# A change to a kernel

A Trainium2 kernel in Tile for eight cores. Each change is traced through the code before it is run; then its result is given, and at the end why.

## The inputs

From the reference program:

~~~python
kernel_name = 'mk_seq_preln_d1_jaxref_r4_9e9750'
~~~

The reference program's inputs, by name, type and shape, before any split over the cores:

~~~text
L0_attn_X: bfloat16 [2, 2048, 256]
L0_attn_Wq: bfloat16 [256, 256]
L0_attn_Wv: bfloat16 [256, 256]
L0_attn_q_norm_w: bfloat16 [16, 16]
L0_attn_v_norm_w: bfloat16 [16, 16]
L0_ffn_Wg: bfloat16 [256, 32]
L0_ffn_W1: bfloat16 [32, 256, 128]
L0_ffn_W2: bfloat16 [32, 128, 256]
L0_ffn_W3: bfloat16 [32, 256, 128]
L0_ffn_Ws1: bfloat16 [256, 256]
L0_ffn_Ws2: bfloat16 [256, 256]
L0_ffn_Ws3: bfloat16 [256, 256]
~~~

## The kernel

This version passes the check below.

~~~python
import contextlib
import numpy as np
import ml_dtypes
import concourse.bass as bass
import concourse.tile as tile
from concourse import mybir
from concourse.libnrt import PhysicalAddress, get_dma_mask_from_physical, logical_to_physical_core_id
F32 = mybir.dt.float32
BF = mybir.dt.bfloat16
ACTF = mybir.ActivationFunctionType
ALU = mybir.AluOpType
AX = mybir.AxisListType
GROUPS = [list(range(8))]
E = 32
CAP = 2048.0
CJ = 32
def input_shard_spec():
    return {"L0_attn_X": ("core_a", ("core_b", "hbm"), None)}
def _consts():
    p = np.arange(128)
    ident = np.eye(128)
    causal = (p[:, None] <= p[None, :]).astype(np.float64)
    strict = (p[:, None] < p[None, :]).astype(np.float64)
    bd = (p[:, None] // 16 == p[None, :] // 16).astype(np.float64)
    ones = np.ones((128, 128))
    even = ((p // 16) % 2 == 0).astype(np.float64)[:, None]
    hsel = np.zeros((128, 32))
    hsel[p, p // 16] = 1.0
    hsel[p, 16 + 8 + p // 16] = 1.0
    a = np.concatenate([ident, bd, hsel, even, 1 - even], axis=1)
    b = np.concatenate([causal, strict, ones], axis=1)
    cm = np.zeros((8, 128, 16), np.float32)
    for me in range(8):
        for r in range(8):
            cm[me, :, r] = float(r < me and r // 4 == me // 4)
            cm[me, :, 8 + r] = float(r < me)
    return a.astype(ml_dtypes.bfloat16), b.astype(ml_dtypes.bfloat16), cm.reshape(8 * 128, 16)
def MASK(src, dst):
    return get_dma_mask_from_physical(src, dst)
def kernel(tc: tile.TileContext, ins: dict, outs: list) -> None:
    nc = tc.nc
    x_in = ins["L0_attn_X"]
    out_rows = outs[0][:, :, :].rearrange("b l d -> (b l) d")
    ca_np, cb_np, cm_np = _consts()
    ca_d = nc.inline_tensor(ca_np, name="ca_d")
    cb_d = nc.inline_tensor(cb_np, name="cb_d")
    cm_d = nc.inline_tensor(cm_np, name="cm_d")
    PE, ACT, DVE, POOL, SP = (mybir.EngineType.PE, mybir.EngineType.Activation, mybir.EngineType.DVE,
                              mybir.EngineType.Pool, mybir.EngineType.SP)
    with contextlib.ExitStack() as st:
        big = st.enter_context(tc.sbuf_pool(name="big", bufs=1))
        wk = st.enter_context(tc.sbuf_pool(name="wk", bufs=3))
        ps = st.enter_context(tc.psum_pool(name="ps", bufs=4))
        def pw(shape, dt=F32):
            return ps.tile(shape, dt, name="w", tag="w", bufs=4)
        def pyt(shape, dt=F32):
            return ps.tile(shape, dt, name="y", tag="y", bufs=2)
        nc.scalar.preload_act_table_set("natural_log_exp_and_others")
        x = big.tile([128, 4, 256], BF, name="x")
        xr = x_in[0, :, :].rearrange("(t p) d -> p t d", p=128)
        for h in range(2):
            nc.sync.dma_start(out=x[:, 2 * h:2 * h + 2, :], in_=xr[:, 2 * h:2 * h + 2, :])
        ca = big.tile([128, ca_np.shape[1]], BF, name="ca")
        cb = big.tile([128, cb_np.shape[1]], BF, name="cb")
        wq = big.tile([128, 2, 256], BF, name="wq")
        wv = big.tile([128, 2, 256], BF, name="wv")
        qwc = big.tile([128, 2], BF, name="qwc")
        vwb = big.tile([128, 256], BF, name="vwb")
        cm = big.tile([128, 16], F32, name="cm")
        wg = big.tile([128, 2, E], BF, name="wg")
        ws1 = big.tile([128, 2, 256], BF, name="ws1")
        ws3 = big.tile([128, 2, 256], BF, name="ws3")
        ws2 = big.tile([128, 2, 256], BF, name="ws2")
        nc.scalar.dma_start(out=ca[:], in_=ca_d[:, :])
        nc.sync.dma_start(out=wv[:], in_=ins["L0_attn_Wv"][:, :].rearrange("(c p) d -> p c d", p=128))
        nc.scalar.dma_start(out=vwb[:], in_=ins["L0_attn_v_norm_w"][:, :].flatten().partition_broadcast(128))
        nc.scalar.dma_start(out=qwc[:], in_=ins["L0_attn_q_norm_w"][:, :].flatten().rearrange("(c p) -> p c", p=128))
        nc.sync.dma_start(out=wq[:], in_=ins["L0_attn_Wq"][:, :].rearrange("(c p) d -> p c d", p=128))
        pid = nc.sync.partition_id()
        nc.sync.dma_start(out=cm[:], in_=cm_d[bass.ds(pid * 128, 128), :])
        NU = 4
        wts = [big.tile([128, 3, 8, 256], BF, name=f"wts{u}") for u in range(NU)]
        def load_weights(u, k):
            es = slice(8 * u, 8 * u + 8)
            if k < 2:
                nc.sync.dma_start(out=wts[u][:, k, :, :].rearrange("p e (c h) -> p e c h", c=2),
                                  in_=ins["L0_ffn_W" + "13"[k]][es, :, :].rearrange("e (p c) h -> p e c h", c=2))
            else:
                nc.sync.dma_start(out=wts[u][:, 2, :, :], in_=ins["L0_ffn_W2"][es, :, :].rearrange("e p d -> p e d"))
        wload = [(u, k) for u in range(NU) for k in range(3)]
        EARLY = 4
        for (u, k) in wload[:EARLY]:
            load_weights(u, k)
            if (u, k) == (0, 0):
                nc.sync.dma_start(out=cb[:], in_=cb_d[:, :])
        def load_rest():
            nc.sync.dma_start(out=wg[:], in_=ins["L0_ffn_Wg"][:, :].rearrange("(p c) e -> p c e", c=2))
            nc.sync.dma_start(out=ws1[:], in_=ins["L0_ffn_Ws1"][:, :].rearrange("(p c) h -> p c h", c=2))
            nc.sync.dma_start(out=ws3[:], in_=ins["L0_ffn_Ws3"][:, :].rearrange("(p c) h -> p c h", c=2))
            nc.sync.dma_start(out=ws2[:], in_=ins["L0_ffn_Ws2"][:, :].rearrange("(c p) d -> p c d", p=128))
            for (u, k) in wload[EARLY:]:
                load_weights(u, k)
        ident = ca[:, 0:128]
        bd = ca[:, 128:256]
        hsel = [ca[:, 256 + 16 * c:272 + 16 * c] for c in range(2)]
        even = ca[:, 288:289]
        odd = ca[:, 289:290]
        causal = cb[:, 0:128]
        strict = cb[:, 128:256]
        ones = cb[:, 256:384]
        st.enter_context(tc.manual_schedule(engines={PE, ACT, DVE, POOL, SP}))
        every = big.tile([128, 8, 32], BF, name="every")
        coll1 = tc.collective(replica_groups=GROUPS, shared_outs=[every[:]], sems=1)
        cc1 = coll1.__enter__()
        zer = big.tile([128, 512], BF, name="zer")
        nc.vector.memset(zer[:], 0.0)
        eps = big.tile([128, 2], F32, name="eps")
        nc.vector.memset(eps[:, 0:1], 1e-5)
        nc.vector.memset(eps[:, 1:2], 1e-8)
        pwm = pw([128, 512])
        for _ in range(9):
            nc.tensor.matmul(pwm[:], lhsT=zer[:, 0:128], rhs=zer[:], start=True, stop=True)
        iota = big.tile([128, 4, CJ, 8], BF, name="iota")
        nc.gpsimd.iota(iota[:], pattern=[[0, 4], [1, CJ], [0, 8]], base=1, channel_multiplier=0,
                       allow_small_or_imprecise_dtypes=True)
        vwq = big.tile([128, 2, 128], BF, name="vwq")
        qeo = big.tile([128, 2, 2], F32, name="qeo")
        cmI = big.tile([128, 8, 128], BF, name="cmI")
        nc.gpsimd.tensor_tensor(out=qeo[:, :, 0], in0=qwc[:], in1=even.to_broadcast([128, 2]), op=ALU.mult)
        nc.gpsimd.tensor_tensor(out=qeo[:, :, 1], in0=qwc[:], in1=odd.to_broadcast([128, 2]), op=ALU.mult)
        stats = big.tile([128, 2, 4, 6], F32, name="stats")
        mv = big.tile([128, 2, 4, 2], F32, name="mv")
        rs = big.tile([128, 2, 4], F32, name="rs")
        nb = big.tile([128, 2, 4], F32, name="nb")
        def ln_stats(i, src, t):
            nc.vector.bn_stats(out=stats[:, i, t, :], in_=src[:, t, :])
            nc.vector.bn_aggr(out=mv[:, i, t, :], in_=stats[:, i, t, :])
        def rsqrt(dst, src, e, scale=1.0):
            nc.scalar.activation(out=dst, in_=src, func=ACTF.Ln, bias=eps[:, e:e + 1], scale=scale)
            nc.scalar.activation(out=dst, in_=dst, func=ACTF.Exp, scale=-0.5)
        def ln_rstd(i, hf):
            hs = slice(2 * hf, 2 * hf + 2)
            rsqrt(rs[:, i, hs], mv[:, i, hs, 1], 0)
        def ln_apply(i, src, dst, t, eng):
            if eng == "v":
                nc.vector.tensor_scalar(out=dst[:, t, :], in0=src[:, t, :], scalar1=mv[:, i, t, 0:1],
                                        scalar2=rs[:, i, t:t + 1], op0=ALU.subtract, op1=ALU.mult)
            else:
                nc.vector.scalar_tensor_tensor(out=nb[:, i, t:t + 1], in0=mv[:, i, t, 0:1], scalar=-1.0,
                                               in1=rs[:, i, t:t + 1], op0=ALU.mult, op1=ALU.mult)
                nc.scalar.activation(out=dst[:, t, :], in_=src[:, t, :], func=ACTF.Identity,
                                     scale=rs[:, i, t:t + 1], bias=nb[:, i, t:t + 1])
        def cp(eng, out, in_):
            if eng == "v":
                return nc.vector.tensor_copy(out=out, in_=in_)
            return nc.scalar.copy(out=out, in_=in_)
        xn = big.tile([128, 4, 256], BF, name="xn")
        wvT = big.tile([128, 2, 256], BF, name="wvT")
        wvs = big.tile([128, 2, 256], BF, name="wvs")
        wqT = big.tile([128, 2, 256], BF, name="wqT")
        xnT = big.tile([128, 2, 512], BF, name="xnT")
        qT = big.tile([128, 2, 512], BF, name="qT")
        sqT = big.tile([128, 2, 512], BF, name="sqT")
        kT = [big.tile([128, 2, 512], BF, name=f"kT{i}") for i in range(2)]
        vn = big.tile([128, 4, 256], BF, name="vn")
        rv = big.tile([128, 2, 32], F32, name="rv")
        rmsq = big.tile([128, 4, 16], F32, name="rmsq")
        rq = big.tile([128, 4, 16], F32, name="rq")
        xr = big.tile([128, 4, 256], BF, name="xr")
        Lb = [None] + [big.tile([128, 2, 128], BF, name=f"Lb{t}") for t in range(1, 4)]
        Sbd = big.tile([128, 2, 128], BF, name="Sbd")
        mine = big.tile([128, 32], BF, name="mine")
        x1 = big.tile([128, 4, 256], F32, name="x1")
        xf = big.tile([128, 4, 256], BF, name="xf")
        xfT = big.tile([128, 2, 512], BF, name="xfT")
        def flip_weight(w, wT):
            pt = pw([128, 2, 256], BF)
            for c in range(2):
                for o in range(2):
                    nc.tensor.transpose(pt[:, c, o * 128:(o + 1) * 128], w[:, o, c * 128:(c + 1) * 128], ident)
            nc.scalar.copy(out=wT[:], in_=pt[:])
        def transposes(src, hf, strided):
            pt = pw([128, 2, 256], BF)
            for c in range(2):
                for tt in range(2):
                    t = 2 * hf + tt
                    sl = src[:, t, c::2] if strided else src[:, t, c * 128:(c + 1) * 128]
                    nc.tensor.transpose(pt[:, c, tt * 128:(tt + 1) * 128], sl, ident)
            return pt
        def projT(wT, hf, alloc):
            p = alloc([128, 2, 256])
            for c in range(2):
                for k in range(2):
                    nc.tensor.matmul(p[:, c, :], lhsT=wT[:, k, c * 128:(c + 1) * 128],
                                     rhs=xnT[:, k, hf * 256:(hf + 1) * 256], start=(k == 0), stop=(k == 1))
            return p
        def pot(shape, dt=F32):
            return ps.tile(shape, dt, name="o", tag="o", bufs=2)
        for t in (0, 1):
            ln_stats(0, x, t)
        ln_rstd(0, 0)
        nc.vector.bn_stats(out=stats[:, 0, 2, :], in_=x[:, 2, :])
        nc.vector.bn_stats(out=stats[:, 0, 3, :], in_=x[:, 3, :])
        ln_apply(0, x, xn, 0, "v")
        ln_apply(0, x, xn, 1, "v")
        for t in (2, 3):
            nc.vector.bn_aggr(out=mv[:, 0, t, :], in_=stats[:, 0, t, :])
        ln_rstd(0, 1)
        flip_weight(wv, wvT)
        nc.gpsimd.tensor_tensor(out=wvs[:], in0=wvT[:], in1=vwb[:].unsqueeze(1).to_broadcast([128, 2, 256]),
                                op=ALU.mult)
        pt = transposes(xn, 0, False)
        cp("v", xnT[:, :, 0:256], pt[:])
        ln_apply(0, x, xn, 2, "v")
        ln_apply(0, x, xn, 3, "v")
        pt = transposes(xn, 1, False)
        cp("v", xnT[:, :, 256:512], pt[:])
        flip_weight(wq, wqT)
        for c in range(2):
            nc.gpsimd.tensor_tensor(out=vwq[:, c, :], in0=bd, in1=qwc[:, c:c + 1].to_broadcast([128, 128]), op=ALU.mult)
        nc.gpsimd.tensor_tensor(out=cmI[:], in0=ident.unsqueeze(1).to_broadcast([128, 8, 128]),
                                in1=cm[:, 0:8].unsqueeze(2).to_broadcast([128, 8, 128]), op=ALU.mult)
        sqv, pv = [], []
        for hf in range(2):
            p = projT(wvT, hf, pw)
            sq = wk.tile([128, 2, 256], BF, name="sq")
            nc.scalar.activation(out=sq[:], in_=p[:], func=ACTF.Square)
            sqv.append(sq)
        for c in range(2):
            for i in range(2):
                nc.vector.tensor_scalar(out=kT[i][:, c, :], in0=xnT[:, c, :], scalar1=qeo[:, c, i:i + 1],
                                        scalar2=None, op0=ALU.mult)
        for hf in range(2):
            p = pw([128, 2, 256])
            for tt in range(2):
                t = 2 * hf + tt
                for c in range(2):
                    nc.tensor.matmul(p[:, tt, :], lhsT=xnT[:, c, t * 128:(t + 1) * 128], rhs=wvs[:, c, :],
                                     start=(c == 0), stop=(c == 1))
            pv.append(p)
            pss = pyt([128, 2, 16])
            for tt in range(2):
                for c in range(2):
                    nc.tensor.matmul(pss[:, tt, :], lhsT=sqv[hf][:, c, tt * 128:(tt + 1) * 128], rhs=hsel[c],
                                     start=(c == 0), stop=(c == 1), skip_group_check=True)
            rsqrt(rv[:, hf, :], pss[:].rearrange("p t h -> p (t h)"), 1, 1.0 / 16)
        pq = [projT(wqT, hf, pot) for hf in range(2)]
        for hf in range(2):
            nc.scalar.copy(out=qT[:, :, hf * 256:(hf + 1) * 256], in_=pq[hf][:])
        for hf in range(2):
            nc.vector.tensor_tensor(
                out=vn[:, 2 * hf:2 * hf + 2, :].rearrange("p t (h d) -> p (t h) d", d=16),
                in0=pv[hf][:].rearrange("p t (h d) -> p (t h) d", d=16),
                in1=rv[:, hf, :].unsqueeze(2).to_broadcast([128, 32, 16]), op=ALU.mult)
        def state(n, alloc):
            pS = alloc([128, 2, 128])
            for t in range(n):
                for c in range(2):
                    nc.tensor.matmul(pS[:, c, :], lhsT=xn[:, t, c * 128:(c + 1) * 128],
                                     rhs=vn[:, t, c * 128:(c + 1) * 128], start=(t == 0 and c == 0),
                                     stop=(t == n - 1), skip_group_check=True)
            return pS
        ats, pas = {}, {}
        KEEP_WARM = ()
        def scores(k):
            score_mm(k)
            raw_mask(k)
        def fill(n):
            pf = pw([128, 512])
            for _ in range(n):
                nc.tensor.matmul(pf[:], lhsT=zer[:, 0:128], rhs=zer[:], start=True, stop=True)
        def score_mm(k):
            tp, kk = divmod(k, 8)
            c, g = divmod(kk, 4)
            pa = pw([128, 4, 128])
            if k in KEEP_WARM:
                nc.tensor.matmul(pa[:], lhsT=zer[:, 0:128], rhs=zer[:], start=True, stop=True, skip_group_check=True)
            for j in range(4):
                t, par = tp * 2 + j // 2, j % 2
                nc.tensor.matmul(pa[:, j, :],
                                 lhsT=kT[par][g * 32:(g + 1) * 32, c, t * 128:(t + 1) * 128],
                                 rhs=qT[g * 32:(g + 1) * 32, c, t * 128:(t + 1) * 128],
                                 start=True, stop=True, skip_group_check=True)
            pas[k] = pa
        def dve_mask(k):
            at = ats[k] = wk.tile([128, 4, 128], BF, name="at", bufs=14)
            nc.vector.tensor_tensor(out=at[:], in0=pas[k][:], in1=causal.unsqueeze(1).to_broadcast([128, 4, 128]),
                                    op=ALU.mult)
        def raw_mask(k):
            at = ats[k] = wk.tile([128, 4, 128], BF, name="at", bufs=14)
            raw = wk.tile([128, 4, 128], BF, name="raw", bufs=6)
            nc.scalar.copy(out=raw[:], in_=pas[k][:])
            nc.gpsimd.affine_select(out=at[:], in_=raw[:], pattern=[[0, 4], [1, 128]], base=0,
                                    channel_multiplier=-1, compare_op=ALU.is_ge, fill=0.0)
        def intra(k):
            tp, kk = divmod(k, 8)
            c, g = divmod(kk, 4)
            for j in range(4):
                t, h = tp * 2 + j // 2, c * 8 + g * 2 + j % 2
                nc.tensor.matmul(po[t][:, h * 16:(h + 1) * 16], lhsT=ats[k][:, j, :],
                                 rhs=vn[:, t, h * 16:(h + 1) * 16], start=False, stop=False, skip_group_check=True)
        def inter(t, S):
            for c in range(2):
                nc.tensor.matmul(po[t][:, c * 128:(c + 1) * 128], lhsT=qT[:, c, t * 128:(t + 1) * 128],
                                 rhs=S[:, c, :], start=False, stop=False, skip_group_check=True)
        def local_state(n):
            pS = state(n, pyt)
            nc.vector.tensor_tensor(out=Lb[n][:], in0=pS[:], in1=vwq[:], op=ALU.mult)
        scores(0)
        scores(1)
        pS = state(4, pw)
        nc.vector.tensor_tensor(out=sqT[:, :, 0:256], in0=qT[:, :, 0:256], in1=qT[:, :, 0:256], op=ALU.mult)
        tot = wk.tile([128, 2, 128], F32, name="tot", bufs=1)
        nc.vector.tensor_tensor(out=tot[:], in0=pS[:], in1=vwq[:], op=ALU.mult)
        with nc.allow_low_precision(reason="one nonzero term per sum"):
            nc.vector.tensor_reduce(out=mine[:].rearrange("p (c d) -> p c d", c=2),
                                    in_=tot[:].rearrange("p c (h d) -> p c d h", d=16), axis=AX.X, op=ALU.add)
        inc = cc1.remote_dma_broadcast_einops(every[:], mine[:], remote_sem=cc1.sems[0], repeat="R p f -> S p R f")
        cc1.wait_inc(cc1.sems[0], inc, acquire=[every[:]])
        coll1.__exit__(None, None, None)
        nc.sync.dma_start(out=wts[1][0:1, 1, 0, 0:1], in_=every[0:1, 0, 0:1])
        load_rest()
        po2 = [pot([128, 2, 256]) for _ in range(2)]
        po = [po2[t // 2][:, t % 2, :] for t in range(4)]
        def clear(i, n=1):
            for _ in range(n):
                nc.tensor.matmul(po2[i][:], lhsT=zer[:, 0:128], rhs=zer[:], start=True, stop=False,
                                 skip_group_check=True)
        def residual(i):
            ts_ = slice(2 * i, 2 * i + 2)
            nc.vector.tensor_tensor(out=xr[:, ts_, :].rearrange("p t (h d) -> p (t h) d", d=16),
                                    in0=x[:, ts_, :].rearrange("p t (h d) -> p (t h) d", d=16),
                                    in1=rmsq[:, ts_, :].rearrange("p t h -> p (t h)").unsqueeze(2)
                                    .to_broadcast([128, 32, 16]), op=ALU.mult)
        def add_residual(i):
            nc.tensor.matmul(po2[i][:], lhsT=ident, rhs=xr[:, 2 * i:2 * i + 2, :], start=False, stop=False,
                             skip_group_check=True)
        def query_scale():
            pss = pyt([128, 4, 16])
            for t in range(4):
                for c in range(2):
                    nc.tensor.matmul(pss[:, t, :], lhsT=sqT[:, c, t * 128:(t + 1) * 128], rhs=hsel[c],
                                     start=(c == 0), stop=(c == 1), skip_group_check=True)
            nc.scalar.activation(out=rq[:], in_=pss[:], func=ACTF.Ln, bias=eps[:, 1:2], scale=1.0 / 16)
            nc.scalar.activation(out=rmsq[:], in_=rq[:], func=ACTF.Exp, scale=0.5)
            nc.scalar.activation(out=rq[:], in_=rq[:], func=ACTF.Exp, scale=-0.5)
        def incoming():
            psin = pyt([128, 32])
            for r in range(8):
                nc.tensor.matmul(psin[:], lhsT=cmI[:, r, :], rhs=every[:, r, :], start=(r == 0), stop=(r == 7))
            nc.vector.tensor_tensor(
                out=Sbd[:].rearrange("p c (h d) -> p c h d", d=16),
                in0=bd.rearrange("p (h d) -> p h d", d=16).unsqueeze(1).to_broadcast([128, 2, 8, 16]),
                in1=psin[:].rearrange("p (c d) -> p c d", c=2).unsqueeze(2).to_broadcast([128, 2, 8, 16]),
                op=ALU.mult)
        def square_q(i):
            sl = slice(i * 256, (i + 1) * 256)
            nc.vector.tensor_tensor(out=sqT[:, :, sl], in0=qT[:, :, sl], in1=qT[:, :, sl], op=ALU.mult)
        scores(2)
        clear(0)
        square_q(1)
        scores(3)
        clear(0)
        scores(4)
        score_mm(5)
        dve_mask(5)
        clear(1, 2)
        scores(6)
        local_state(1)
        query_scale()
        score_mm(7)
        dve_mask(7)
        scores(8)
        scores(9)
        for k in (0, 1, 2, 3, 5):
            intra(k)
        incoming()
        residual(0)
        scores(10)
        score_mm(11)
        scores(12)
        for k in (4, 6, 7):
            intra(k)
        def attend(t):
            if t:
                inter(t, Lb[t])
            inter(t, Sbd)
        def settle(ts_):
            for t in ts_:
                nc.vector.tensor_tensor(out=x1[:, t, :].rearrange("p (h d) -> p h d", d=16),
                                        in0=po[t].rearrange("p (h d) -> p h d", d=16),
                                        in1=rq[:, t, :].unsqueeze(2).to_broadcast([128, 16, 16]), op=ALU.mult)
            for t in ts_:
                nc.vector.bn_stats(out=stats[:, 1, t, :], in_=x1[:, t, :])
            for t in ts_:
                nc.vector.bn_aggr(out=mv[:, 1, t, :], in_=stats[:, 1, t, :])
        wgp = big.tile([128, 2, 4, 8], BF, name="wgp")
        top = big.tile([128, 4, 8], F32, name="top")
        msk = big.tile([128, 4, E], BF, name="msk")
        rm = big.tile([128, 4, E], BF, name="rm")
        G = [big.tile([128, 4, CJ, 8], BF, name=f"G{t}") for t in range(4)]
        xg = [big.tile([128, 2, 2, 4, CJ, 8], BF, name=f"xg{h}") for h in range(2)]
        nmax = big.tile([128, 4], F32, name="nmax")
        sume = big.tile([128, 4], F32, name="sume")
        ex = big.tile([128, 4, E], F32, name="ex")
        hsh = [big.tile([128, 2, 256], BF, name=f"hsh{k}") for k in range(2)]
        plr = [None, None]
        def choose_logits(hf):
            ts_ = (2 * hf, 2 * hf + 1)
            hs = slice(2 * hf, 2 * hf + 2)
            plr[hf] = pyt([128, 2, 2, E])
            lgt, prk = plr[hf][:, 0, :, :], plr[hf][:, 1, :, :]
            for t in ts_:
                for c in range(2):
                    nc.tensor.matmul(lgt[:, t % 2, :], lhsT=xfT[:, c, t * 128:(t + 1) * 128],
                                     rhs=wgp[:, c, :, :].rearrange("p i g -> p (i g)"),
                                     start=(c == 0), stop=(c == 1), skip_group_check=True)
            for t in ts_:
                nc.vector.max(out=top[:, t, :], in_=lgt[:, t % 2, :])
            nc.vector.tensor_tensor(out=msk[:, hs, :], in0=lgt, in1=top[:, hs, 3:4].to_broadcast([128, 2, E]),
                                    op=ALU.is_ge)
        def choose_rank(hf):
            hs = slice(2 * hf, 2 * hf + 2)
            prk = plr[hf][:, 1, :, :]
            nc.tensor.matmul(prk, lhsT=strict, rhs=msk[:, hs, :], start=True, stop=True, skip_group_check=True)
            nc.vector.tensor_scalar(out=nmax[:, hs], in0=top[:, hs, 0], scalar1=-1.0, scalar2=None, op0=ALU.mult)
            nc.vector.scalar_tensor_tensor(out=rm[:, hs, :], in0=prk, scalar=1.0, in1=msk[:, hs, :],
                                           op0=ALU.add, op1=ALU.mult)
        def onehot(t, eng):
            eng.tensor_tensor(
                out=G[t][:], in0=rm[:, t, :].rearrange("p (i g) -> p i g", g=8).unsqueeze(2)
                .to_broadcast([128, 4, CJ, 8]), in1=iota[:], op=ALU.is_equal)
        def exps(hf):
            for t in (2 * hf, 2 * hf + 1):
                nc.scalar.activation(out=ex[:, t, :], in_=plr[hf][:, 0, t % 2, :], func=ACTF.Exp,
                                     bias=nmax[:, t:t + 1], accum_out=sume[:, t:t + 1])
        def gather(t, engs):
            n = 0
            for c in range(2):
                for k in range(2):
                    pg = pw([128, 512])
                    nc.tensor.matmul(pg[:], lhsT=xf[:, t, c::2],
                                     rhs=G[t][:, 2 * k:2 * k + 2, :, :].rearrange("p i j g -> p (i j g)"),
                                     start=True, stop=True, skip_group_check=True)
                    cp(engs[n], xg[t // 2][:, c, t % 2, 2 * k:2 * k + 2, :, :].rearrange("p i j g -> p (i j g)"), pg[:])
                    n += 1
        def shared_in(hf):
            sl = slice(hf * 256, (hf + 1) * 256)
            pg, pu = pw([128, 2, 256]), pw([128, 2, 256])
            for (p_, w_) in ((pg, ws1), (pu, ws3)):
                for k in range(2):
                    for c in range(2):
                        nc.tensor.matmul(p_[:, k, :], lhsT=w_[:, c, k * 128:(k + 1) * 128], rhs=xfT[:, c, sl],
                                         start=(c == 0), stop=(c == 1), skip_group_check=True)
            return pg, pu
        def shared_act(hf, pg, pu):
            s = wk.tile([128, 2, 256], BF, name="s")
            nc.scalar.activation(out=s[:], in_=pg[:], func=ACTF.Silu)
            nc.vector.tensor_tensor(out=hsh[hf][:], in0=s[:], in1=pu[:], op=ALU.mult)
        def shared_out(hf):
            for t in (2 * hf, 2 * hf + 1):
                for k in range(2):
                    nc.tensor.matmul(po[t], lhsT=hsh[hf][:, k, (t % 2) * 128:(t % 2 + 1) * 128], rhs=ws2[:, k, :],
                                     start=False, stop=False, skip_group_check=True)
        nc.gpsimd.tensor_copy(out=wgp[:].rearrange("p c i g -> p c g i"),
                              in_=wg[:].rearrange("p c (g i) -> p c g i", i=4))
        attend(0)
        attend(1)
        add_residual(0)
        scores(13)
        scores(14)
        scores(15)
        dve_mask(11)
        settle((0, 1))
        local_state(2)
        local_state(3)
        residual(1)
        ln_rstd(1, 0)
        ln_apply(1, x1, xf, 1, "a")
        ln_apply(1, x1, xf, 0, "v")
        for k in range(8, 14):
            intra(k)
        add_residual(1)
        attend(2)
        intra(14)
        intra(15)
        attend(3)
        pt0 = transposes(xf, 0, True)
        cp("a", xfT[:, :, 0:256], pt0[:])
        settle((2, 3))
        choose_logits(0)
        ln_rstd(1, 1)
        ln_apply(1, x1, xf, 3, "a")
        ln_apply(1, x1, xf, 2, "v")
        fill(2)
        choose_rank(0)
        onehot(0, nc.vector)
        pt1 = transposes(xf, 1, True)
        cp("a", xfT[:, :, 256:512], pt1[:])
        fill(2)
        choose_logits(1)
        gather(0, "aaaa")
        choose_rank(1)
        onehot(1, nc.vector)
        exps(0)
        exps(1)
        gather(1, "aava")
        onehot(2, nc.vector)
        onehot(3, nc.vector)
        clear(0)
        clear(1)
        cnt = big.tile([128, E], F32, name="cnt")
        cntall = big.tile([128, 8, E], F32, name="cntall")
        wf = big.tile([128, 4, E], F32, name="wf")
        wfb = big.tile([128, 4, E], BF, name="wfb")
        pc = pyt([128, 4, E])
        nc.tensor.matmul(pc[:], lhsT=ones, rhs=msk[:], start=True, stop=True, skip_group_check=True)
        cts = big.tile([128, 4, E], F32, name="cts")
        nc.vector.tensor_copy(out=cts[:], in_=pc[:])
        nc.vector.tensor_reduce(out=cnt[:], in_=cts[:].rearrange("p t e -> p e t"), axis=AX.X, op=ALU.add)
        nc.vector.reciprocal(out=sume[:], in_=sume[:])
        with tc.collective(replica_groups=GROUPS, shared_outs=[cntall[:]], sems=1) as cc:
            inc = cc.remote_dma_broadcast_einops(cntall[:], cnt[:], remote_sem=cc.sems[0], repeat="R p f -> S p R f")
            cc.wait_inc(cc.sems[0], inc, acquire=[cntall[:]])
        base = big.tile([128, 5, E], F32, name="base")
        def capacity():
            nc.gpsimd.tensor_tensor(out=ex[:], in0=ex[:], in1=msk[:], op=ALU.mult)
            nc.gpsimd.tensor_tensor(out=wf[:], in0=ex[:], in1=sume[:].unsqueeze(2).to_broadcast([128, 4, E]),
                                    op=ALU.mult)
            tmp2 = wk.tile([128, 8, E], F32, name="tmp2", bufs=1)
            nc.vector.tensor_tensor(out=tmp2[:], in0=cntall[:],
                                    in1=cm[:, 8:16].unsqueeze(2).to_broadcast([128, 8, E]), op=ALU.mult)
            nc.vector.tensor_reduce(out=base[:, 0, :], in_=tmp2[:].rearrange("p r f -> p f r"), axis=AX.X, op=ALU.add)
            for t in range(3):
                nc.gpsimd.tensor_tensor(out=base[:, t + 1, :], in0=base[:, t, :], in1=cts[:, t, :], op=ALU.add)
            nc.gpsimd.tensor_tensor(out=base[:, 0:4, :], in0=base[:, 0:4, :], in1=rm[:], op=ALU.add)
            nc.vector.scalar_tensor_tensor(out=wfb[:], in0=base[:, 0:4, :], scalar=CAP, in1=wf[:], op0=ALU.is_le,
                                           op1=ALU.mult)
        Gw = [big.tile([128, 4, CJ, 8], BF, name=f"Gw{t}") for t in range(4)]
        GwT = big.tile([128, 4, 8, 128], BF, name="GwT")
        ysb = [big.tile([128, NU, 2, 2, 256], BF, name=f"ysb{h}") for h in range(2)]
        def weigh(t):
            nc.gpsimd.tensor_tensor(
                out=Gw[t][:], in0=G[t][:], in1=wfb[:, t, :].rearrange("p (i g) -> p i g", g=8).unsqueeze(2)
                .to_broadcast([128, 4, CJ, 8]), op=ALU.mult)
        def flip(t):
            pt = pw([128, 8, 128], BF)
            gw = Gw[t][:].rearrange("p i j g -> p (i j g)")
            for g in range(8):
                nc.tensor.transpose(pt[:, g, :], gw[:, g::8], ident)
            cp("v" if t % 2 else "a", GwT[:, t, :, :], pt[:])
        def ffn_in(hf, u):
            pg, pu = pw([128, 2, 4, 64]), pw([128, 2, 4, 64])
            for (p_, k) in ((pg, 0), (pu, 1)):
                for gg in range(2):
                    for i in range(4):
                        for c in range(2):
                            nc.tensor.matmul(p_[:, gg, i, :],
                                             lhsT=wts[u][:, k, 4 * gg + i, c * 128:(c + 1) * 128],
                                             rhs=xg[hf][:, c, :, i, :, 2 * u + gg],
                                             start=(c == 0), stop=(c == 1), skip_group_check=True)
            s = wk.tile([128, 2, 4, 64], BF, name="s")
            nc.scalar.activation(out=s[:], in_=pg[:], func=ACTF.Silu)
            hh = wk.tile([128, 2, 4, 64], BF, name="hh")
            nc.vector.tensor_tensor(out=hh[:], in0=s[:], in1=pu[:], op=ALU.mult)
            return hh
        def ffn_out(hf, u, hh):
            for gg in range(2):
                py = pyt([128, 2, 256])
                for tt in range(2):
                    for i in range(4):
                        nc.tensor.matmul(py[32 * i:32 * i + 32, tt, :], lhsT=hh[:, gg, i, tt * 32:(tt + 1) * 32],
                                         rhs=wts[u][:, 2, 4 * gg + i, :], start=True, stop=True, skip_group_check=True)
                cp("v" if gg and u % 2 else "a", ysb[hf][:, u, gg, :, :], py[:])
        o = [big.tile([128, 256], BF, name=f"o{t}") for t in range(4)]
        allo = [big.tile([128, 8, 256], BF, name=f"allo{t}") for t in range(4)]
        rows = out_rows.rearrange("(r t p) d -> t p r d", t=4, p=128)
        phys = [[logical_to_physical_core_id(lg, n4, trn_type="TRN2") for lg in range(128)] for n4 in range(2)]
        n_arms = 128 if phys[0] == phys[1] else 512
        def scatter(t):
            hf, tt = t // 2, t % 2
            for u in range(NU):
                for gg in range(2):
                    nc.tensor.matmul(po[t], lhsT=GwT[:, t, 2 * u + gg, :], rhs=ysb[hf][:, u, gg, tt, :], start=False,
                                     stop=(u == NU - 1 and gg == 1), skip_group_check=True)
            nc.vector.tensor_tensor(out=o[t][:], in0=po[t], in1=x1[:, t, :], op=ALU.add)
        def ship(ts_):
            with tc.collective(replica_groups=GROUPS, shared_outs=[allo[t][:] for t in ts_], sems=len(ts_)) as cc:
                for arm in tc.SwitchCoreId([POOL, SP], n=n_arms):
                    lgc = arm.logical % 128
                    me = lgc % 8
                    ph = phys[arm.node_id_4 & 1]
                    dst = PhysicalAddress.from_phys(ph[lgc - me])
                    for k, t in enumerate(ts_):
                        cc.remote_dma(allo[t][:, me, :], o[t][:], remote_sem=cc.sems[k], pid=dst.pnc,
                                      routing_id=dst.rid, dma_engine_mask=MASK(ph[lgc], ph[lgc - me]))
                    if me == 0:
                        for k, t in enumerate(ts_):
                            n = sum(bin(MASK(ph[lgc + r], ph[lgc])).count("1") for r in range(8))
                            cc.wait_inc(cc.sems[k], n, acquire=[allo[t][:]])
                            nc.sync.dma_start(out=rows[t], in_=allo[t][:])
        hh = ffn_in(0, 0)
        sh = shared_in(0)
        shared_act(0, *sh)
        h2 = ffn_in(0, 1)
        ffn_out(0, 0, hh)
        hh = h2
        gather(2, "avav")
        shared_out(0)
        sh = shared_in(1)
        shared_act(1, *sh)
        capacity()
        for t in range(4):
            weigh(t)
        h2 = ffn_in(0, 2)
        ffn_out(0, 1, hh)
        hh = h2
        gather(3, "avav")
        shared_out(1)
        h2 = ffn_in(0, 3)
        ffn_out(0, 2, hh)
        hh = h2
        h2 = ffn_in(1, 0)
        ffn_out(0, NU - 1, hh)
        hh = h2
        flip(0)
        h2 = ffn_in(1, 1)
        flip(1)
        ffn_out(1, 0, hh)
        hh = h2
        scatter(0)
        h2 = ffn_in(1, 2)
        scatter(1)
        ffn_out(1, 1, hh)
        hh = h2
        flip(2)
        h2 = ffn_in(1, 3)
        flip(3)
        ffn_out(1, 2, hh)
        ffn_out(1, 3, h2)
        scatter(2)
        scatter(3)
        ship((0, 1, 2, 3))
~~~

## The check

Each version is built for the chip and then run in the instruction-level simulator with its race detector on. The run must end, and the outputs must be finite and agree with the reference within bounds. A version can fail by a data race, a semaphore race, a deadlock, NaN or inf, wrong values, a read of memory that it has not written, or a refusal by the build. The simulator fills memory that was never written with NaN and refuses most reads of bytes that still belong to an earlier tile. Tile gives a tile its slot at its first write; tiles of one tag take their slots in the order in which the code first writes them, while other ready work may be reordered; a deadlock over slots is found when the kernel is built.

## Change 1, to the kernel above

~~~diff
--- before.py
+++ after.py
@@ -523,6 +523,31 @@
             inc = cc.remote_dma_broadcast_einops(cntall[:], cnt[:], remote_sem=cc.sems[0], repeat="R p f -> S p R f")
             cc.wait_inc(cc.sems[0], inc, acquire=[cntall[:]])
         base = big.tile([128, 5, E], F32, name="base")
+        most = big.tile([128, 2], F32, name="most")
+        over = big.tile([128, 1], mybir.dt.int32, name="over")
+        nc.vector.tensor_reduce(out=most[:, 0:1], in_=cts[:].rearrange("p t e -> p (t e)"), axis=AX.X, op=ALU.max)
+        nc.vector.tensor_scalar(out=over[:], in0=most[:, 0:1], scalar1=float(CJ), scalar2=None, op0=ALU.is_gt)
+        wo = big.tile([128, 4, E], F32, name="wo")
+        so = big.tile([128, 512], BF, name="so")
+        ho = big.tile([128, 512], BF, name="ho")
+        def spill():
+            nc.vector.scalar_tensor_tensor(out=wo[:], in0=rm[:], scalar=float(CJ), in1=wfb[:], op0=ALU.is_gt, op1=ALU.mult)
+            pg, pu, py = pw([128, 512]), pw([128, 512]), pyt([128, 2, 256])
+            for u in range(NU):
+                for e in range(8):
+                    col = (e % 4) * 8 + 2 * u + e // 4
+                    for (p_, k) in ((pg, 0), (pu, 1)):
+                        for c in range(2):
+                            nc.tensor.matmul(p_[:], lhsT=wts[u][:, k, e, c * 128:(c + 1) * 128], rhs=xfT[:, c, :],
+                                             start=(c == 0), stop=(c == 1))
+                    nc.scalar.activation(out=so[:], in_=pg[:], func=ACTF.Silu)
+                    nc.vector.tensor_tensor(out=ho[:], in0=so[:], in1=pu[:], op=ALU.mult)
+                    for t in range(4):
+                        nc.tensor.matmul(py[:, t % 2, :], lhsT=ho[:, t * 128:(t + 1) * 128], rhs=wts[u][:, 2, e, :],
+                                         start=True, stop=True, skip_group_check=True)
+                        nc.vector.scalar_tensor_tensor(out=x1[:, t, :], in0=py[:, t % 2, :],
+                                                       scalar=wo[:, t, col:col + 1], in1=x1[:, t, :],
+                                                       op0=ALU.mult, op1=ALU.add)
         def capacity():
             nc.gpsimd.tensor_tensor(out=ex[:], in0=ex[:], in1=msk[:], op=ALU.mult)
             nc.gpsimd.tensor_tensor(out=wf[:], in0=ex[:], in1=sume[:].unsqueeze(2).to_broadcast([128, 4, E]),
@@ -628,6 +653,9 @@
         flip(1)
         ffn_out(1, 0, hh)
         hh = h2
+        flag = nc.values_load(over[0:1, 0:1], engines=[PE, ACT, DVE, POOL, SP], min_val=0, max_val=1)
+        with tc.If(flag > 0):
+            spill()
         scatter(0)
         h2 = ffn_in(1, 2)
         scatter(1)
~~~

### Trace

1. The diff in order.
 - Hunk 1 adds `most` ([128,2] F32) and `over` ([128,1] int32), filled on DVE from `cts`. It adds `wo` ([128,4,32] F32) and `so`, `ho` ([128,512] BF) in pool `big`.
 - Hunk 1 also defines `spill()`, which uses two tiles of tag "w" and one of tag "y", reads `rm`, `wfb`, `xfT`, `wts`, and updates `x1`.
 - Hunk 2 loads `over[0:1, 0:1]` into registers of five engines after `ffn_out(1, 0, hh)`, and runs `spill()` under `tc.If(flag > 0)` before `scatter(0)`.

2. SBUF space, as the pool is full, in bytes per partition with 32-byte padding.
 - Inputs and constants `x` to `ws2`: 2048+608+768+2048+32+512+64+128+3072 = 9280. `wts`: 4×12288 = 49152, giving 58432.
 - `every` to `nb`: 512+1024+32+2048+512+32+2048+192+64+32+32 = 6528, giving 64960.
 - `xn` to `xfT`: 2048+3072+6144+4096+2048+768+2048+1536+512+64+4096+4096 = 30528, giving 95488.
 - `wgp` to `hsh`: 128+128+256+256+8192+16384+64+512+2048 = 27968, giving 123456.
 - `cnt` to `allo`: 2432 for `cnt`, `cntall`, `wf`, `wfb`, `cts`, then 640+8192+8192+16384+2048+16384 = 54272 in all, giving 177728.
 - `wk`: sq 3072, at 14336, raw 6144, tot 1024, s 3072, hh 3072, tmp2 1024 = 31744. The old total is 209472.
 - New: 32+32+512+1024+1024 = 2624, total 212096. The Trainium skill gives 224 KiB less 16 KiB of DMA scratch, about 208 KiB. The sum fits with about 700 bytes to spare. Any builder-held constants are unseen, so a small risk stays.

3. PSUM. Tags "w" 4, "y" 2, "o" 2 make 8 banks already. `pw([128, 512])` and `pyt([128, 2, 256])` in F32 are 2048 bytes each, one bank, so no slot size grows. Each matmul output is 512 or 256 columns, within one bank.

4. Can the new tiles stall for slots? Before the `If`, the last "w" tiles are those of `ffn_in(1, 1)` and `flip(1)`, and the last "y" tiles are those of `ffn_out(1, 0, hh)`. Their readers (Silu, the `hh` product, `cp`) all precede the `If` in code. Inside, `pg`, `pu`, `py` are three tiles held through 32 trips, with no further allocation. Afterwards `ffn_in(1, 2)` takes two "w" tiles. No tile waits on something behind it.

5. The flag. `cts` comes from `pc` with `lhsT=ones`, so each partition holds the counts of tile t for each expert. `most[:, 0:1]` is the maximum over 128 values. `most[:, 1]` is never written and never read. `over` is `is_gt` 32.0, converted to int32: 0 or 1, within `min_val=0, max_val=1`. The write covers all 128 partitions, so `over[0:1, 0:1]` is initialised. DVE is legal for reduce-max along the free axis and for a compare written as int32 to SBUF. The load follows the DVE write by a tracked dependency.

6. Is `wfb` ready when `spill` multiplies by it? `capacity()` is called after `shared_out(0)`, well before the `If`; `spill` is only defined earlier. `wfb` is the weight after the CAP test. `wo = (rm > 32) * wfb` is then the weight of assignments whose rank within the tile exceeds 32. `rm` is bf16 holding integers up to 128, exact. `G` compares `rm` with `iota` values 1..32, so those ranks match no slot and are not counted twice.

7. Expert-to-column map. `wgp` is filled from `"p c (g i) -> p c g i"` with i=4, so expert 4g+i sits at column 8i+g. For u, e: expert 8u+e gives g = 2u+e//4, i = e%4. First trip u=0,e=0: column 0, expert 0. Middle u=1,e=5: g=3, i=1, column 11, and the code gives 8+2+1 = 11. Last u=3,e=7: g=7, i=3, column 31, and the code gives 24+6+1 = 31. The map holds, and agrees with `ffn_in`, which pairs weight `4 * gg + i` with slot `2 * u + gg`.

8. Weight layout. `wts[u][:, k, e, c*128:(c+1)*128]` holds rows 2p+c of W1/W3; `xfT` comes from `transposes(xf, hf, True)` with `src[:, t, c::2]`, features 2p+c. They match. `ho` is [hidden, 512 tokens]; `ho[:, t*128:...]` times W2 [hidden, 256] gives [token, 256]. Token order is t then partition, as in `x1[:, t, :]` and `wo[:, t, ...]`.

9. PSUM traffic in `spill`. `pg` and `pu` are separate banks, each a closed start/stop pair, so each `first_mm` disturbs nothing else. `py`: t=0 fills half 0, DVE reads it; t=1 fills half 1 of the same bank; t=2 refills half 0. Could PE write half 1 while DVE reads half 0, a collision by the Trainium skill's bank × quadrant rule? Tile serializes same-bank accesses of two engines within a tensor, so this closes. Clearing bits at t=1 costs nothing, because every output is a single matmul with no later accumulation.

10. `so` and `ho` are single buffers: trip n+1's Silu writes `so` after trip n's product read it, and the next product writes `ho` after four matmuls read it. Tile tracks both. The DVE update reads `py` (the only PSUM tensor input), an F32 [128,1] scalar and `x1`, writing `x1` at identical addresses: legal.

11. `x1` ordering. Readers before the `If` are `bn_stats` and `ln_apply`, long done. `scatter(t)` reads it afterwards and adds it to `po[t]`. The result is po + x1 + spilled part, correct whether or not the branch is taken. `po2` stays in its own "o" banks, untouched by the block.

12. Control flow. All five engines hold the flag and branch alike. The block has no DMA and no cross-core signal, so cores may differ. `SwitchCoreId` comes later in `ship`. Silu was already in use before and after the block. How `tc.If` combines with `manual_schedule` is not shown in the printed lines; nothing in them forbids it.

13. Weighing. No fault was found in indices, order, slots or values. The riskiest new access is the `x1` update under a condition; the tracked dependency to `scatter(t)`'s `in1=x1[:, t, :]` and the all-engine flag close it. Residual doubt is a build refusal, from about 700 spare bytes or the branch under manual scheduling. The forecast is that the version should pass.

Verdict before the run: it passes the check (chance of passing: 72 in 100).

### Result

The version passed the check.

## Why change 1 passed

A near version deadlocked:

~~~text
concourse.bass_interp.DeadlockException: Deadlock detected!
Tile hh_1174 (needed by I-1164, BassTileConditionalBlock from kernel.py::658) is waiting for a slot of tag 'hh' (without tag= or offset=, a tile's tag is its name) of pool 'wk' (bufs=3); only 1 of that tag's slots is held (by hh_1118), but this control-flow block can't start until as many are free as its body uses.
If the tiles on a line above must be live at the same time, raise bufs= for their tag or give some of them another tag.
Core 0, ins I-1871, InstMatmult from kernel.py::610 deadlocked waiting for instruction I-1164, BassTileConditionalBlock from kernel.py::658 to start in instruction I-1871
[cut]
~~~

From that version to this one:

~~~diff
--- before.py
+++ after.py
@@ -528,26 +528,25 @@
         nc.vector.tensor_reduce(out=most[:, 0:1], in_=cts[:].rearrange("p t e -> p (t e)"), axis=AX.X, op=ALU.max)
         nc.vector.tensor_scalar(out=over[:], in0=most[:, 0:1], scalar1=float(CJ), scalar2=None, op0=ALU.is_gt)
+        wo = big.tile([128, 4, E], F32, name="wo")
+        so = big.tile([128, 512], BF, name="so")
+        ho = big.tile([128, 512], BF, name="ho")
         def spill():
-            wo = big.tile([128, 4, E], F32, name="wo")
             nc.vector.scalar_tensor_tensor(out=wo[:], in0=rm[:], scalar=float(CJ), in1=wfb[:], op0=ALU.is_gt, op1=ALU.mult)
+            pg, pu, py = pw([128, 512]), pw([128, 512]), pyt([128, 2, 256])
             for u in range(NU):
                 for e in range(8):
                     col = (e % 4) * 8 + 2 * u + e // 4
-                    pg, pu = pw([128, 512]), pw([128, 512])
                     for (p_, k) in ((pg, 0), (pu, 1)):
                         for c in range(2):
                             nc.tensor.matmul(p_[:], lhsT=wts[u][:, k, e, c * 128:(c + 1) * 128], rhs=xfT[:, c, :],
                                              start=(c == 0), stop=(c == 1))
-                    s = wk.tile([128, 2, 4, 64], BF, name="s")
-                    hh = wk.tile([128, 2, 4, 64], BF, name="hh")
-                    nc.scalar.activation(out=s[:].rearrange("p a b c -> p (a b c)"), in_=pg[:], func=ACTF.Silu)
-                    h_ = hh[:].rearrange("p a b c -> p (a b c)")
-                    nc.vector.tensor_tensor(out=h_, in0=s[:].rearrange("p a b c -> p (a b c)"), in1=pu[:], op=ALU.mult)
+                    nc.scalar.activation(out=so[:], in_=pg[:], func=ACTF.Silu)
+                    nc.vector.tensor_tensor(out=ho[:], in0=so[:], in1=pu[:], op=ALU.mult)
                     for t in range(4):
-                        py = pyt([128, 256])
-                        nc.tensor.matmul(py[:], lhsT=h_[:, t * 128:(t + 1) * 128], rhs=wts[u][:, 2, e, :],
-                                         start=True, stop=True)
-                        nc.vector.scalar_tensor_tensor(out=x1[:, t, :], in0=py[:], scalar=wo[:, t, col:col + 1],
-                                                       in1=x1[:, t, :], op0=ALU.mult, op1=ALU.add)
+                        nc.tensor.matmul(py[:, t % 2, :], lhsT=ho[:, t * 128:(t + 1) * 128], rhs=wts[u][:, 2, e, :],
+                                         start=True, stop=True, skip_group_check=True)
+                        nc.vector.scalar_tensor_tensor(out=x1[:, t, :], in0=py[:, t % 2, :],
+                                                       scalar=wo[:, t, col:col + 1], in1=x1[:, t, :],
+                                                       op0=ALU.mult, op1=ALU.add)
         def capacity():
             nc.gpsimd.tensor_tensor(out=ex[:], in0=ex[:], in1=msk[:], op=ALU.mult)
~~~

The break could most easily have come at entry to `with tc.If(flag > 0):`. The rule is printed in the message: a control-flow block "can't start until as many are free as its body uses", counted per tag.

At that point `h2 = ffn_in(1, 1)` has been written and renamed by `hh = h2`. Its reader, `ffn_out(1, 1, hh)`, stands after the block. One `hh` slot of pool `wk` is therefore held across the `If`; the message names it `hh_1118`, likely this tile.

The near version wrote `hh = wk.tile([128, 2, 4, 64], BF, name="hh")` in 32 trips, 32 tiles of a tag that has 3 slots. The block needed 3 free slots and had 2. The held slot frees only after the matmuls of `ffn_out(1, 1, hh)`, which stand behind the block, a cycle. The message shows PE stopped there: `InstMatmult` I-1871, which by its line is the matmul of `scatter`, the first PE work behind the block, waits for block I-1164.

The passing version writes `so` and `ho`, tiles of `big` with tags of their own, and asks for no `hh` slot. It also takes `pg, pu, py` once, before the loops: 2 of the 4 "w" slots and 1 of the 2 "y" slots. All earlier readers of those two tags precede the block in code. `po2` stays live across it, but in tag "o", which the body does not use.

On a chip. No chip run of this version is shown, and a pass in the simulator leaves that open.

The trace in hindsight. The forecast was right. Step 4 decided it for "w" and "y": readers before the `If`, and three tiles for all 32 trips. The trace reached the key point only partly: no step noted that the `hh` tile of `ffn_in(1, 1)` stays live across the block, and step 10 checked reuse of `so` and `ho` without saying that they ask for no `hh` slot. The sum of step 2 recounts to 212096. The pass settles the doubts about space and about `tc.If` under manual scheduling, which step 12 left to unseen lines. Whether any core took the branch is not printed, so the arithmetic of steps 7 to 11 may not have run.

To carry over. When a Tile conditional block is put into a software-pipelined sequence, list the tiles written before it and read after it, and check per tag that enough slots remain free for all that the body uses.
